# A change to a kernel

A Trainium2 kernel in raw Bass. Each change is traced through the code before it is run; then its result is given, and at the end why.

## The inputs

From the reference program:

~~~python
kernel_name = 'mk_adj_resnorm_d1_adj_r2_5f6a17'
_drawn_inputs = setup_inputs
def setup_inputs(seed: int=0):
    np.random.seed(seed)
    _w = jnp.asarray
    def _rec_inputs():
        import jax
        import jax.numpy as jnp
        _gk = jax.random.key(seed)
        x = -9.806e-05 + 1 * jax.random.normal(jax.random.fold_in(_gk, 1), (2048, 128), jnp.float32)
        _a = jax.random.bernoulli(jax.random.fold_in(_gk, 2), 0.00195312, (2048, 2048))
        _a = jnp.logical_or(_a, jnp.swapaxes(_a, -1, -2))
        _a = jnp.logical_or(_a, jnp.eye(2048, dtype=bool))
        _af = _a.astype(jnp.float32)
        _af = _af * jax.random.uniform(jax.random.fold_in(_gk, 3), (2048, 2048), jnp.float32, 0.05, 1)
        adj = _af
        return (x, adj)
    x, adj = _rec_inputs()
    def _L0_gnn_setup():
        import jax, jax.numpy as jnp
        import numpy as np
        N_NODE = 2048
        N_FEA_IN = 128
        N_FEA_OUT = 128
        key = jax.random.key(seed)
        k_x, k_a, k_w, k_att = jax.random.split(key, 4)
        stdv_w = 1.0 / np.sqrt(N_FEA_OUT)
        stdv_a = 1.0 / np.sqrt(2 * N_FEA_OUT)
        X = jax.random.normal(k_x, (N_NODE, N_FEA_IN), dtype=jnp.float32)
        A = jax.random.uniform(k_a, (N_NODE, N_NODE), dtype=jnp.float32)
        W = jax.random.uniform(k_w, (N_FEA_IN, N_FEA_OUT), minval=-stdv_w, maxval=stdv_w, dtype=jnp.float32)
        a = jax.random.uniform(k_att, (1, 2 * N_FEA_OUT), minval=-stdv_a, maxval=stdv_a, dtype=jnp.float32)
        return {'X': X, 'A': A, 'W': W, 'a': a}
    _L0_gnn_all = _L0_gnn_setup()
    _L0_gnn_in = {k: v for k, v in _L0_gnn_all.items() if k in ('W', 'a')}
    del _L0_gnn_all
    return {'x': x, 'adj': adj, 'L0_gnn_W': _L0_gnn_in['W'], 'L0_gnn_a': _L0_gnn_in['a']}
def setup_inputs(seed=0):
    import zlib
    import numpy as np
    out = dict(_drawn_inputs(seed))
    spreads = {}
    factors = {}
    for name, (base, spread) in spreads.items():
        noise = np.random.default_rng([zlib.crc32(name.encode()), seed]).standard_normal(out[name].shape)
        drawn = base * np.exp(spread * noise) if base else spread * noise
        out[name] = jnp.asarray(drawn.astype(out[name].dtype))
    for name, factor in factors.items():
        out[name] = (out[name] * factor).astype(out[name].dtype)
    return out
~~~

## The kernel

This version passes the check below. Parts that the changes do not touch are left out, as marked.

~~~python
import concourse.bass as bass
from concourse import mybir
from contextlib import ExitStack
import numpy as np
P = 128
W = 512
FEAT = 128
SLOPE = 0.01
EPS = 1e-5
NONE = 30000.0
TINY = 1e-18
NODES = 2048
NB = NODES // P
NS = 2 * NB - 1
BATCH = ((0, 8), (8, 16), (16, 20), (20, 24), (24, 28), (28, NS))
EARLY = 3
LOGS_AT = {1: 3, 5: 4, 9: 5}
EXPS_AT = {2: 3, 6: 4, 10: 5}
LOWS_AT = {3: 3, 7: 4, 11: 5}
WEIGHTS_AT = {0: 1, 4: 2, 8: 3}
CROW = 9
FLIGHT = 4
OWN_CASTS = 2
AHEAD = 3
LRING = 3
OWN = 11
LAG = 2
XG = 4
SUMS_AT = tuple((0,) if t == 0 else (1, 2) if t == 1 else (t,) if 3 <= t < 13 else (13, 14) if t == 13 else (15,) if t == 14 else () for t in range(NB))
R = 128
R2 = 96
DSCALE = 8 * float(np.log(2.0))
def constants():
    q = np.arange(P)
    b = (q % 32) // NB
    cols = [np.where(b == 0, 1.0 - SLOPE, 0.0), np.where(b == 0, q % NB, -(q % NB)), 1.0 - b, -1.0 * b]
    rows = np.concatenate([np.arange(NB) + NB - 1.0, np.arange(NS) * 1.0, np.arange(NB) * P + P - 1.0, np.arange(NB) * P])
    cst = np.concatenate([np.stack(cols, 1), np.broadcast_to(rows, (P, rows.size))], 1).astype(np.float32)
    before = (q[:, None] < q[None, :]).astype(np.float32)
    ids = np.stack(np.broadcast_arrays(P * np.arange(NB)[None, :], q[:, None]), 2).astype(np.float32)
    return cst, before, ids
def graph_attention_layernorm(nc, xT, x, adjT, w, wT, a2, cst, before, ids, out):
# ... lines 43 to 47 left out
    ALU = mybir.AluOpType
    ACT = mybir.ActivationFunctionType
    AX = mybir.AxisListType
    N = NODES
    NC = N // W
    H = N // 2
    NG = 3
    ctx = ExitStack()
    with ctx:
        def sb(name, shape, dt=F32):
            return ctx.enter_context(nc.sbuf_tensor(name, shape, dt))
        def sem(name):
            return ctx.enter_context(nc.semaphore(name))
        def dram(name, shape, dt=F32):
            return nc.dram_tensor(name, shape, dt, kind="Internal").ap()
        A = sb("A", [P, 2, NB, 2, H], F16)
        stage = sb("stage", [P, NG * H])
        rrow = sb("rrow", [P, N])
        crow = sb("crow", [P, N])
        D = sb("D", [P, 2, NS, P], F16)
        xws = sb("xws", [P, N])
# ... lines 69 to 72 left out
        E = sb("E", [P, NB, R], F16)
        wbias = sb("wbias", [P, NB])
        c99 = sb("c99", [P, NB])
# ... lines 76 to 86 left out
        ident = sb("ident", [P, P])
# ... lines 88 to 92 left out
        epst = sb("epst", [P, 2])
        rstd = rest
# ... lines 95 to 105 left out
        mv = spare[:, 768:768 + 2 * NB].rearrange("p (b v) -> p b v", v=2)
# ... lines 107 to 121 left out
        slot_hot = xws[0:NB, 480:480 + NS]
# ... lines 123 to 136 left out
        lz = [tmp[:, 0:H], tmp[:, H:N]]
        wx = [stage[:, 0:W]] + [zlate[:, :]] * 3
        xw_c = stage[:, N + FEAT:N + 2 * FEAT + 1]
        L_t = [stage[:, i * H:(i + 1) * H] for i in range(LRING)]
        BT = rrow
        Bn = crow[:, :].bitcast(F16).rearrange("p (b d f) -> p b d f", b=NB, d=2)
        B16 = D[:, :, :, :].rearrange("p a s j -> p (a s j)")[:, 0:2 * N].rearrange("p (b d f) -> p b d f", b=NB, d=2)
        HT = rrow
        xs = stage[:, 0:N]
# ... lines 146 to 148 left out
        def of_block(b):
            return (b // 3, b % 3 * (FEAT + 1)) if b < 12 else (5 + (b - 12) // 2, b % 2 * (FEAT + 1))
        ps = ctx.enter_context(nc.psum_tensor("ps", [P, 8, W], F32))
        num = [ps[:, c, :] for c in range(NC)]
        num2 = [ps[:, 2 * i:2 * i + 2, :].rearrange("p c w -> p (c w)") for i in range(2)]
        sum_bank = [2, 3, 6, 7]
        bt = [ps[:, NC + c, :] for c in range(NC)]
        names = """warm_sb p_rst rst_sb slot_hot p_slot in_w in_x0 in_x1 in_x2 in_x3 in_ws in_c p_wa wa_sb p_row p_col r_even r_odd rcol_sb ccol_sb p_xw xw_sb xw_out
            const ramp flags flags_used flags_sum own vals_r vals_c pv where hots p_place perm_r perm_c rs_ready cs_ready thr hot p_pre top p_top rowtop cmax crow_t crow_sb
            slots_ready mask_ready hi_done hi_dve lo_dve e_zero e_hi e_ready p_sums sums_hi sums_sb
            m_ready e_exp v d_z d_exp d_lo bias_ready w_exp w_hi w_lo num_ready
# ... lines 160 to 162 left out
        S = {n: sem(n) for n in names}
        block = ctx.enter_context(nc.Block())
        def wait_lo(engine, n):
            engine.wait_ge(S["lo_dve"], n + 1)
        def low_part(engine, n):
            h, b = divmod(n, NB)
            return engine.scalar_tensor_tensor(A[:, h, b, 1, :], raw[n], ecol[:, b:b + 1], A[:, h, b, 0, :], ALU.mult, ALU.subtract)
        def batch(i):
            s0, s1 = BATCH[i]
            z = zlate[:, 0:(s1 - s0) * P] if i >= 2 else tmp[:, i * H:(i + 1) * H]
            return (z, [D[:, d, s0:s1, :].rearrange("p s j -> p (s j)") for d in range(2)], s1)
        @block.sync
        def _(sp):
            sp.dma_start(wTs[:, :], wT).then_inc(S["in_w"], 16)
            sp.dma_start(a2s[:, :], a2).then_inc(S["in_w"], 16)
            for c in range(NC):
                sp.dma_start(xTs[:, c * W:(c + 1) * W], xT[:, c * W:(c + 1) * W]).then_inc(S[f"in_x{c}"], 16)
            sp.dma_start(ws[:, :], w).then_inc(S["in_ws"], 16)
            sp.dma_start(tri[:, :], before).then_inc(S["in_c"], 16)
            sp.dma_start(idt[:, :, :], ids).then_inc(S["in_c"], 16)
            sp.dma_start(cstt[:, :], cst).then_inc(S["in_c"], 16)
            sp.wait_ge(S["xw_sb"], 2)
            sp.dma_start(d_xw.rearrange("(b p) f -> p b f", p=P), stage[:, 0:N].rearrange("p (b f) -> p b f", b=NB)
                         ).then_inc(S["xw_out"], 16)
            sp.wait_ge(S["bt_added"], NB * NC)
            sp.dma_start(xs.rearrange("p (b f) -> p b f", b=NB), x.rearrange("(b p) f -> p b f", p=P)).then_inc(S["x_in"], 16)
            sp.wait_ge(S["b_out"], 16 * NB)
            for g in range(4):
                sp.dma_start(B16[:, 4 * g:4 * g + 4, :, :].rearrange("p b d f -> p b (d f)"),
                             d_b.rearrange("(b p) f -> p b f", p=P)[:, 4 * g:4 * g + 4, :]).then_inc(S[f"b_in{g}"], 16)
            for c in range(NC):
                sp.wait_ge(S["y_ready"], c + 1)
                sp.dma_start(out.rearrange("(b p) f -> p b f", p=P)[:, 4 * c:4 * c + 4, :],
                             y[:, 4 * c:4 * c + 4, :]).then_inc(S["stored"], 16)
            sp.wait_ge(S["stored"], 16 * NC)
        @block.gpsimd
        def _(pool):
            nc.gpsimd.memset(ident[:, :], 1.0).then_inc(S["const"], 1)
# ... lines 201 to 220 left out
            def values(i, col, n, done):
                nc.gpsimd.tensor_scalar(vals[:, i, :, 0:2], idt[:, :, :], 1.0 if i else 2.0, None, ALU.mult).then_inc(S["pv"], 1)
                nc.gpsimd.tensor_copy(vals[:, i, :, 2], col[:, :]).then_inc(S["pv"], 1)
                pool.wait_ge(S["pv"], n + 2)
                nc.gpsimd.tensor_tensor(left, col[:, :], vals[:, i, :, 2], ALU.subtract).then_inc(S["pv"], 1)
                pool.wait_ge(S["pv"], n + 3)
                nc.gpsimd.tensor_copy(vals[:, i, :, 3], left).then_inc(S["pv"], 1)
                pool.wait_ge(S["pv"], n + 4)
                nc.gpsimd.tensor_tensor(left, left, vals[:, i, :, 3], ALU.subtract).then_inc(S["pv"], 1)
                pool.wait_ge(S["pv"], n + 5)
                nc.gpsimd.tensor_copy(vals[:, i, :, 4], left).then_inc(S[done], 1)
# ... lines 232 to 238 left out
            def fetch(n):
                h, b = divmod(n, NB)
                if NB <= n < 2 * NB - 1:
                    wait_lo(pool, b + 1)
                nc.gpsimd.indirect_dma_start(
                    out=raw[n], out_offset=None, in_=rows,
                    in_offset=bass.IndirectOffsetOnAxis(ap=perm[:, 0, h, b:b + 1], axis=0)).then_inc(S[f"g{b}"], 16)
            for n in range(NB):
                if n >= FLIGHT:
                    pool.wait_ge(S[f"g{n - FLIGHT}"], 16)
                fetch(n)
            pool.wait_ge(S["perm_c"], 1)
            pool.wait_ge(S["xw_out"], 16)
            for b in range(NB):
# ... lines 253 to 258 left out
            for b in range(NB):
                if b % 4 == 0 and b != 4:
                    pool.wait_ge(S["b_lo"], max(b // 4, 1))
                nc.gpsimd.indirect_dma_start(
                    out=d_b, out_offset=bass.IndirectOffsetOnAxis(ap=ranku[:, b:b + 1], axis=0),
                    in_=Bn[:, b, :, :].rearrange("p d f -> p (d f)"), in_offset=None).then_inc(S["b_out"], 16)
        def transpose_back(pe, c):
            pe.wait_ge(S["ht_sb"], c + 1)
            for b in range(4 * c, 4 * c + 4):
                mm = nc.tensor.transpose(num[c][:, (b % 4) * P:(b % 4 + 1) * P], HT[:, b * P:(b + 1) * P], ident[:, :])
            mm.then_inc(S["h_t"], 1)
        @block.tensor
        def _(pe):
            def keep_warm(count, bank):
                for _ in range(count):
                    nc.tensor.matmul(ps[:, bank, :], sums[:, 0:P], sums[:, 0:W], start=True, stop=True)
# ... lines 275 to 277 left out
            nc.tensor.matmul(bt[0][:, 0:2], wTs[:, :], a2s[:, :], start=True, stop=True).then_inc(S["p_wa"], 1)
# ... lines 279 to 281 left out
            def rows_of(c):
                pe.wait_ge(S[f"in_x{c}"], 16)
                nc.tensor.matmul(num[c], wa[:, 1, :], xTs[:, c * W:(c + 1) * W], start=True, stop=True).then_inc(S["p_row"], 1)
            def columns_of_r():
                for b in range(NB):
                    if b % 4 == 0:
                        h, c = divmod(b // 4, 2)
                        pe.wait_ge(S["r_odd"] if c else S["r_even"], h + 1)
                    mm = nc.tensor.transpose(bt[3][:, 32 * b:32 * b + 32], rrow[0:32, b * P:(b + 1) * P], ident[0:32, 0:32])
                mm.then_inc(S["p_col"], 1)
            def rows_of_xw_c(b):
                bank, o = of_block(b)
                return nc.tensor.matmul(ps[:, bank, o:o + FEAT + 1], xTs[:, b * P:(b + 1) * P], xw_c, start=True, stop=True)
# ... lines 295 to 314 left out
            def place_sorted(i):
                for b in range(NB):
                    pe.wait_ge(S["hots"], i * NB + b + 1)
                    mm = nc.tensor.matmul(bt[1][:, 0:5 * NB], lowhot[:, b, :], moved[:, b, :, :].rearrange("p v h -> p (v h)"),
                                          start=(b == 0), stop=(b == NB - 1))
                mm.then_inc(S["p_place"], 1)
# ... lines 321 to 327 left out
            nc.tensor.transpose(num[0][0:NB, 0:P], rs[:, :], ident[:, :]).then_inc(S["p_rst"], 1)
# ... lines 329 to 341 left out
            nc.tensor.matmul(num[1][:, 0:NS], rst, slot_hot, start=True, stop=True).then_inc(S["p_slot"], 1)
            pe.wait_ge(S["e_hi"], 3)
            pe.wait_ge(S["e_ready"], 1)
            def add_sums(n):
                h, b = divmod(n, NB)
                wait_lo(pe, n)
                for c in range(2):
                    bank = sum_bank[2 * h + c]
                    nc.tensor.matmul(ps[0:R, bank, :], E[:, b, :], A[:, h, b, 0, c * W:(c + 1) * W],
                                     start=(b == 0), stop=False, skip_group_check=True)
                    mm = nc.tensor.matmul(ps[0:R2, bank, :], E[:, b, 0:R2], A[:, h, b, 1, c * W:(c + 1) * W],
                                          start=False, stop=(b == NB - 1), skip_group_check=True)
                if b == NB - 1:
                    mm.then_inc(S["p_sums"], 1)
            for n in range(NB):
                add_sums(n)
            pe.wait_ge(S["crow_sb"], 1)
            pe.wait_ge(S["w_lo"], 1)
            pe.wait_ge(S["d_lo"], 2)
            HW = W // 2
            def add_num(t):
                h, J = divmod(t, NB)
                bank = 2 * (t % 2)
                lo = pe.value_load(lohi[0:1, 0, J:J + 1], min_val=0, max_val=NB - 1)
                hi1 = pe.value_load(lohi[0:1, 1, J:J + 1], min_val=1, max_val=NB)
                if J == 0:
                    pe.wait_ge(S["sums_sb"], 2 * h + 2)
                if h == 0 and J % 4 == 0:
                    pe.wait_ge(S["w_lo"], J // 4 + 1)
                if h == 0 and J % 4 == 1:
                    pe.wait_ge(S["d_lo"], 3 + J // 4)
                if t >= 2:
                    pe.wait_ge(S["att_ready"], t - 1)
                for c in range(2):
                    o = h * H + c * W
                    nc.tensor.matmul(num[bank + c][:, 0:HW], wgt[0:R, J * P:(J + 1) * P], sums[0:R, o:o + HW],
                                     start=True, stop=False, skip_group_check=True)
                with pe.Fori(lo, hi1) as k:
                    slot = J + (NB - 1) - k
                    for d, a in ((0, 0), (0, 1), (1, 0)):
                        for c in range(2):
                            nc.tensor.matmul(num[bank + c], D[:, d, bass.ds(slot, 1), :], A[:, h, bass.ds(k, 1), a, c * W:(c + 1) * W],
                                             start=False, stop=False, skip_group_check=True)
                for c in range(2):
                    o = h * H + c * W + HW
                    mm = nc.tensor.matmul(num[bank + c][:, HW:W], wgt[0:R, J * P:(J + 1) * P], sums[0:R, o:o + HW],
                                          start=False, stop=True, skip_group_check=True)
                mm.then_inc(S["num_ready"], 1)
            def add_bt(t):
                h, J = divmod(t, NB)
                if h == 0 and J % XG == 0:
                    pe.wait_ge(S[f"xws_in{J // XG}"], 16 * XG)
                pe.wait_ge(S["att_ready"], t + 1)
                for c in range(2):
                    nc.tensor.matmul(bt[2 * h + c], xws[:, J * FEAT:(J + 1) * FEAT], L_t[t % LRING][:, c * W:(c + 1) * W],
                                     start=(J == 0), stop=(J == NB - 1)).then_inc(S["bt_added"], 1)
            def transpose_b(c, to):
                for b in range(4 * c, 4 * c + 4):
                    mm = nc.tensor.transpose(ps[:, to, (b % 4) * P:(b % 4 + 1) * P], BT[:, b * P:(b + 1) * P], ident[:, :])
                return mm
            for t in range(2 * NB):
                add_num(t)
                if t < NB:
                    for b in SUMS_AT[t]:
                        add_sums(NB + b)
                if t >= LAG:
                    add_bt(t - LAG)
                if t == NB + LAG + 1:
                    pe.wait_ge(S["bt0_sb"], 1)
                    transpose_b(0, NC)
                    transpose_b(1, NC + 1).then_inc(S["b_t0"], 1)
            for t in range(2 * NB - LAG, 2 * NB):
                add_bt(t)
            for c in (2, 3):
                pe.wait_ge(S["bt_sb" if c == 2 else "bt3_sb"], 1)
                transpose_b(c, c - 2).then_inc(S["b_t"], 1)
            for c in range(NC):
                for k in range(NB):
                    if c == 0 and k % 4 == 0:
                        pe.wait_ge(S[f"b_in{k // 4}"], 16)
                    if c and k == 5:
                        transpose_back(pe, c - 1)
                    for i, (d, a) in enumerate(((0, 0), (0, 1), (1, 0))):
                        mm = nc.tensor.matmul(bt[c], B16[:, k, d, :], A[:, c // 2, k, a, c % 2 * W:(c % 2 + 1) * W],
                                              start=(k == 0 and i == 0), stop=(k == NB - 1 and i == 2))
                mm.then_inc(S["ht"], 1)
            transpose_back(pe, NC - 1)
        @block.scalar
        def _(act):
            nc.scalar.preload_act_table_set("natural_log_exp_and_others")
# ... lines 432 to 458 left out
            def weights(g):
                if g:
                    act.wait_ge(S["d_lo"], g + 2)
                for j in range(4):
                    J = 4 * g + j
                    nc.scalar.activation(wx[g][:, j * P:(j + 1) * P], crow[:, J * P:(J + 1) * P], ACT.Exp, bias=wbias[:, J:J + 1],
                                         scale=cstt[:, 0:1]).then_inc(S["w_exp"], 1)
                act.wait_ge(S["w_exp"], 4 * (g + 1))
                nc.scalar.copy(wgt[:, g * W:(g + 1) * W], wx[g]).then_inc(S["w_hi"], 1)
            def high_part(n):
                act.wait_ge(S[f"g{n}"], 16)
                nc.scalar.activation(A[:, 0, n, 0, :], raw[n], ACT.Copy, scale=ecol[:, n:n + 1]).then_inc(S["hi_done"], 1)
# ... lines 471 to 479 left out
            def den_logs(i):
                z, _, s1 = batch(i)
                if i > 2:
                    act.wait_ge(S["w_lo"], i - 1)
                for s in range(BATCH[i][0], s1):
                    o = (s - BATCH[i][0]) * P
                    nc.scalar.activation(z[:, o:o + P], crow[:, bass.ds(jc[s], P)], ACT.Relu, bias=rslot[:, s:s + 1],
                                         scale=1.0 - SLOPE).then_inc(S["d_z"], 1)
            def den_exps(i):
                z, (hi16, _), s1 = batch(i)
                act.wait_ge(S["d_z"], s1)
                nc.scalar.activation(hi16, z, ACT.Exp, bias=sc[:, 5:6])
                nc.scalar.activation(z, z, ACT.Exp, bias=sc[:, 5:6]).then_inc(S["d_exp"], 1)
# ... lines 493 to 503 left out
            def split_sums(c):
                act.wait_ge(S["p_sums"], c // 2 + 1)
                nc.scalar.copy(sums[0:R, c * W:(c + 1) * W], ps[0:R, sum_bank[c], :]).then_inc(S["sums_hi"], 1)
            def leaky_row(t):
                h, J = divmod(t, NB)
                if t >= 2:
                    act.wait_ge(S["sub_done"], t - 1)
                nc.scalar.activation(lz[t % 2], rrow[:, h * H:(h + 1) * H], ACT.Relu, bias=c99[:, J:J + 1], scale=1.0 - SLOPE
                                     ).then_inc(S["lz_ready"], 1)
            for c in range(2):
                split_sums(c)
# ... lines 515 to 517 left out
            act.wait_ge(S["bias_ready"], 1)
            leaky_row(0)
            act.wait_ge(S["w_lo"], 1)
            for t in range(2 * NB):
                h, J = divmod(t, NB)
                L = L_t[t % LRING]
                act.wait_ge(S["num_ready"], t + 1)
                if t >= LRING:
                    act.wait_ge(S["bt_added"], 2 * (t - LRING + 1))
                nc.scalar.activation(L, num2[t % 2], ACT.Square, scale=1.0 / 256).then_inc(S["sq_done"], 1)
                act.wait_ge(S["sq_done"], t + 1)
                nc.scalar.activation(L, L, ACT.Ln, bias=epst[:, 1:2]).then_inc(S["ln_done"], 1)
                if t == NB + LAG + 2:
                    act.wait_ge(S["d_z"], NS)
                    act.wait_ge(S["w_exp"], NB)
                    act.wait_ge(S["b_t0"], 1)
                    nc.scalar.copy(Bn[:, 0:NB // 2, 0, :], ps[:, NC:NC + 2, :].rearrange("p c (b f) -> p (c b) f", f=FEAT)).then_inc(S["b0_sb"], 1)
                if t + 1 < 2 * NB:
                    leaky_row(t + 1)
                act.wait_ge(S["sub_done"], t + 1)
                nc.scalar.activation(L, L, ACT.Exp, bias=sc[:, 4:5]).then_inc(S["exp_done"], 1)
                if t in WEIGHTS_AT:
                    weights(WEIGHTS_AT[t])
                if t in LOGS_AT:
                    den_logs(LOGS_AT[t])
                if t in EXPS_AT:
                    den_exps(EXPS_AT[t])
                if t == NB - 2:
                    for c in (2, 3):
                        split_sums(c)
            def b_out(c):
                act.wait_ge(S["b_t"], c - 1)
                nc.scalar.copy(Bn[:, 4 * c:4 * c + 4, 0, :], num[c - 2].rearrange("p (b f) -> p b f", f=FEAT)).then_inc(S["b_sb"], 1)
            act.wait_ge(S["lz_ready"], 2 * NB)
            act.wait_ge(S["bt_added"], 4 * NB)
            nc.scalar.copy(BT[:, 3 * W:N], bt[3]).then_inc(S["bt3_sb"], 1)
            for c in (2, 3):
                b_out(c)
            for c in range(NC):
                act.wait_ge(S["ht"], c + 1)
                nc.scalar.copy(HT[:, c * W:(c + 1) * W], bt[c]).then_inc(S["ht_sb"], 1)
                act.wait_ge(S["var"], c + 1)
                nc.scalar.activation(rstd[:, 4 * c:4 * c + 4], mv[:, 4 * c:4 * c + 4, 1], ACT.Sqrt, bias=epst[:, 0:1]
                                     ).then_inc(S["std"], 1)
        @block.vector
        def _(dve):
            chain = [0]
            def link(ins):
                chain[0] += 1
                ins.then_inc(S["v"], 1)
                dve.wait_ge(S["v"], chain[0])
            V = nc.vector
            V.memset(sums[:, 0:W], 0.0).then_inc(S["warm_sb"], 1)
            dve.wait_ge(S["p_wa"], 1)
            V.tensor_copy(wa[:, :, :], bt[0][:, 0:2].unsqueeze(2).to_broadcast([P, 2, P])).then_inc(S["wa_sb"], 1)
            for c in (1, 3):
                dve.wait_ge(S["p_row"], c + 1)
                V.tensor_copy(rrow[:, c * W:(c + 1) * W], num[c]).then_inc(S["r_odd"], 1)
# ... lines 576 to 592 left out
            def mark_places(i, at):
                V.tensor_scalar(split[:, 1, :], at, P - 1, None, ALU.bitwise_and)
                link(V.tensor_scalar(split[:, 0, :], at, 7, None, ALU.logical_shift_right))
                V.tensor_copy(place[:, 1, :], split[:, 1, :])
                link(V.tensor_tensor(highhot, split[:, 0, :].unsqueeze(2).to_broadcast([P, NB, NB]),
                                     ramp16[:, 0:NB].unsqueeze(1).to_broadcast([P, NB, NB]), ALU.is_equal))
                dve.wait_ge(S["vals_c" if i else "vals_r"], 1)
                V.tensor_tensor(moved, highhot.unsqueeze(2).to_broadcast([P, NB, 5, NB]),
                                vals[:, i, :, :].unsqueeze(3).to_broadcast([P, NB, 5, NB]), ALU.mult)
                for b in range(NB):
                    V.tensor_scalar(lowhot[:, b, :], ramp16[:, 0:P], place[:, 1, b:b + 1], None, ALU.is_equal
                                    ).then_inc(S["hots"], 1)
# ... lines 605 to 618 left out
            V.tensor_copy(rcol[:, :], bt[3][:, 0:W:W // NB]).then_inc(S["rcol_sb"], 1)
# ... lines 620 to 669 left out
            def scales():
                rmax = sc[:, 7:8]
                link(V.tensor_tensor(sc[:, 2:3], rmax, sc[:, 2:3], ALU.add))
                link(V.tensor_scalar(sc[:, 3:4], sc[:, 2:3], 1.0 - SLOPE, 0.0, ALU.mult, ALU.max))
                V.tensor_scalar(sc[:, 4:5], sc[:, 3:4], -1.0, None, ALU.mult)
                link(V.tensor_scalar(sc[:, 5:6], sc[:, 3:4], -1.0, DSCALE, ALU.mult, ALU.add))
                link(V.scalar_tensor_tensor(sc[:, 6:7], rmax, cstt[:, 0:1], sc[:, 5:6], ALU.mult, ALU.add))
# ... lines 677 to 705 left out
                V.tensor_scalar(slot_hot, steps[0:NB, 1, :], cstt[0:NB, 1:2], None, ALU.is_equal).then_inc(S["slot_hot"], 1)
            def slot_values():
                dve.wait_ge(S["p_slot"], 1)
                V.tensor_copy(rslot[:, :], num[1][:, 0:NS]).then_inc(S["slots_ready"], 1)
            def den_halves(i):
                z, (hi16, lo16), _ = batch(i)
                dve.wait_ge(S["d_exp"], i + 1)
                V.tensor_tensor(lo16, z, hi16, ALU.subtract).then_inc(S["d_lo"], 1)
            def residual(n):
                if n < NB - OWN_CASTS:
                    dve.wait_ge(S["hi_done"], n + 1)
                else:
                    dve.wait_ge(S["hi_dve"], n - NB + OWN_CASTS + 1)
                low_part(V, n).then_inc(S["lo_dve"], 1)
            def high_part(n):
                h, b = divmod(n, NB)
                dve.wait_ge(S[f"g{b}"], 16 * (h + 1))
                if h:
                    wait_lo(dve, n - 1)
                V.tensor_scalar(A[:, h, b, 0, :], raw[n], ecol[:, b:b + 1], None, ALU.mult).then_inc(S["hi_dve"], 1)
# ... lines 726 to 729 left out
            def weights_low(g):
                dve.wait_ge(S["w_hi"], g + 1)
                V.tensor_tensor(wgt[64:R2, g * W:(g + 1) * W], wx[g][64:R2, :], wgt[64:R2, g * W:(g + 1) * W], ALU.subtract
                                ).then_inc(S["w_lo"], 1)
# ... lines 734 to 739 left out
            for n in range(NB - OWN_CASTS, NB):
                high_part(n)
                residual(n)
            weights_low(0)
            den_halves(1)
            V.tensor_scalar(c99[:, :], cs[:, :], 1.0 - SLOPE, None, ALU.mult).then_inc(S["bias_ready"], 1)
            def split_sums(c):
                dve.wait_ge(S["sums_hi"], c + 1)
                V.tensor_tensor(sums[32:64, c * W:(c + 1) * W], ps[32:64, sum_bank[c], :], sums[32:64, c * W:(c + 1) * W],
                                ALU.subtract).then_inc(S["sums_sb"], 1)
            for c in range(2):
                split_sums(c)
            den_halves(2)
            for b in range(AHEAD):
                high_part(NB + b)
                residual(NB + b)
            for t in range(2 * NB):
                h, J = divmod(t, NB)
                L = L_t[t % LRING]
                dve.wait_ge(S["lz_ready"], t + 1)
                dve.wait_ge(S["ln_done"], t + 1)
                V.tensor_tensor(L, lz[t % 2], L, ALU.subtract).then_inc(S["sub_done"], 1)
                if t - 1 in WEIGHTS_AT:
                    weights_low(WEIGHTS_AT[t - 1])
                if h == 0 and 1 <= J and AHEAD + J - 1 < NB:
                    residual(NB + AHEAD + J - 1)
                dve.wait_ge(S["exp_done"], t + 1)
                V.scalar_tensor_tensor(L, num2[t % 2], 1.0 / 256, L, ALU.mult, ALU.mult).then_inc(S["att_ready"], 1)
                if t == NB + LAG:
                    dve.wait_ge(S["bt_added"], 2 * NB)
                    V.tensor_copy(BT[:, 0:H], ps[:, NC:NC + 2, :].rearrange("p c w -> p (c w)")).then_inc(S["bt0_sb"], 1)
                if t == NB + LAG + 2:
                    dve.wait_ge(S["b0_sb"], 1)
                    V.tensor_tensor(Bn[:, 0:NB // 2, 1, :], ps[:, NC:NC + 2, :].rearrange("p c (b f) -> p (c b) f", f=FEAT),
                                    Bn[:, 0:NB // 2, 0, :], ALU.subtract).then_inc(S["b_lo"], 1)
                if t in LOWS_AT:
                    den_halves(LOWS_AT[t])
                if h == 0 and AHEAD + J < NB:
                    high_part(NB + AHEAD + J)
                if t == NB - 2:
                    for c in (2, 3):
                        split_sums(c)
            dve.wait_ge(S["bt_added"], 4 * NB - 1)
            V.tensor_copy(BT[:, H:H + W], bt[2]).then_inc(S["bt_sb"], 1)
            for c in (2, 3):
                dve.wait_ge(S["b_sb"], c - 1)
                V.tensor_tensor(Bn[:, 4 * c:4 * c + 4, 1, :], num[c - 2].rearrange("p (b f) -> p b f", f=FEAT), Bn[:, 4 * c:4 * c + 4, 0, :],
                                ALU.subtract).then_inc(S["b_lo"], 1)
            dve.wait_ge(S["x_in"], 16)
            dve.wait_ge(S["b_out"], 16 * NB)
            for c in range(NC):
                dve.wait_ge(S["h_t"], c + 1)
                blocks = range(4 * c, 4 * c + 4)
                yc = y[:, 4 * c:4 * c + 4, :].rearrange("p b f -> p (b f)")
                link(V.tensor_tensor(yc, xs[:, c * W:(c + 1) * W], num[c], ALU.add))
                for b in blocks:
                    i = V.bn_stats(stats[:, b, :], y[:, b, :])
                link(i)
                for b in blocks:
                    i = V.bn_aggr(mv[:, b, :], stats[:, b, :])
                i.then_inc(S["var"], 1)
                dve.wait_ge(S["std"], c + 1)
                link(V.reciprocal(rstd[:, 4 * c:4 * c + 4], rstd[:, 4 * c:4 * c + 4]))
                for b in blocks:
                    i = V.tensor_scalar(y[:, b, :], y[:, b, :], mv[:, b, 0:1], rstd[:, b:b + 1], ALU.subtract, ALU.mult)
                i.then_inc(S["y_ready"], 1)
def kernel(x, adj, L0_gnn_W, L0_gnn_a):
# ... lines 807 to 809 left out
    cst, before, ids = constants()
# ... lines 811 to 822 left out
    args = [nc.dram_tensor(n, v.shape, mybir.dt.from_np(v.dtype), kind="ExternalInput").ap() for n, v in arrays.items()]
    args.append(nc.dram_tensor("out", x.shape, mybir.dt.float32, kind="ExternalOutput").ap())
# ... lines 825 to 828 left out
~~~

## The check

Each version is built for the chip and then run in the instruction-level simulator with its race detector on. The run must end, and the outputs must be finite and agree with the reference within bounds. A version can fail by a data race, a semaphore race, a deadlock, NaN or inf, wrong values, a read of memory that it has not written, or a refusal by the build. The simulator fills memory that was never written with NaN and refuses most reads of bytes that still belong to an earlier tile.

## Change 1, to the kernel above

~~~diff
--- before.py
+++ after.py
@@ -14,19 +14,25 @@
 NS = 2 * NB - 1
 BATCH = ((0, 8), (8, 16), (16, 20), (20, 24), (24, 28), (28, NS))
 EARLY = 3
-LOGS_AT = {1: 3, 5: 4, 9: 5}
-EXPS_AT = {2: 3, 6: 4, 10: 5}
+LOGS_AT = {2: 3, 5: 4, 9: 5}
+EXPS_AT = {3: 3, 6: 4, 10: 5}
 LOWS_AT = {3: 3, 7: 4, 11: 5}
-WEIGHTS_AT = {0: 1, 4: 2, 8: 3}
+WEIGHTS_AT = {1: 1, 4: 2, 8: 3}
 CROW = 9
-FLIGHT = 4
+IDLE_FROM = 11
 OWN_CASTS = 2
-AHEAD = 3
+CAST_AT = ((1,), (2,), (3,), (4, 5), (6,), (7, 8), (9,), (10, 11), (12,), (13,), (14,), (15,))
 LRING = 3
 OWN = 11
 LAG = 2
 XG = 4
-SUMS_AT = tuple((0,) if t == 0 else (1, 2) if t == 1 else (t,) if 3 <= t < 13 else (13, 14) if t == 13 else (15,) if t == 14 else () for t in range(NB))
+SUMS_AT = ((0,), (), (1,), (2,), (3,), (4, 5), (6,), (7, 8), (9,), (10, 11), (12,), (13,), (14,), (15,), (), ())
+HALVED = NB - 1
+LAST = 2 * NB + NB - HALVED
+ITEMS = ([(t // NB, t % NB, 0, 2) for t in range(NB + HALVED)]
+         + [(1, J, c, 1) for c in range(2) for J in range(HALVED, NB)])
+FULL = NB + HALVED
+PARTS = ((0, 4), (4, 4), (8, 4), (12, 2), (14, 2))
 R = 128
 R2 = 96
 DSCALE = 8 * float(np.log(2.0))
@@ -153,7 +159,7 @@
         num2 = [ps[:, 2 * i:2 * i + 2, :].rearrange("p c w -> p (c w)") for i in range(2)]
         sum_bank = [2, 3, 6, 7]
         bt = [ps[:, NC + c, :] for c in range(NC)]
-        names = """warm_sb p_rst rst_sb slot_hot p_slot in_w in_x0 in_x1 in_x2 in_x3 in_ws in_c p_wa wa_sb p_row p_col r_even r_odd rcol_sb ccol_sb p_xw xw_sb xw_out
+        names = """b_late warm_sb p_rst rst_sb slot_hot p_slot in_w in_x0 in_x1 in_x2 in_x3 in_ws in_c p_wa wa_sb p_row p_col r_even r_odd rcol_sb ccol_sb p_xw xw_sb xw_out
             const ramp flags flags_used flags_sum own vals_r vals_c pv where hots p_place perm_r perm_c rs_ready cs_ready thr hot p_pre top p_top rowtop cmax crow_t crow_sb
             slots_ready mask_ready hi_done hi_dve lo_dve e_zero e_hi e_ready p_sums sums_hi sums_sb
             m_ready e_exp v d_z d_exp d_lo bias_ready w_exp w_hi w_lo num_ready
@@ -167,6 +173,16 @@
         def low_part(engine, n):
             h, b = divmod(n, NB)
             return engine.scalar_tensor_tensor(A[:, h, b, 1, :], raw[n], ecol[:, b:b + 1], A[:, h, b, 0, :], ALU.mult, ALU.subtract)
+        def added_upto(t):
+            return 2 * min(t, FULL) + max(0, t - FULL)
+        def num_of(t):
+            return num2[t % 2] if t < FULL else num[t % 4]
+        def att_before(t):
+            if t < FULL:
+                return t - 1
+            return FULL if t % 4 // 2 == (FULL - 1) % 2 else FULL - 1
+        def wide(t):
+            return W * ITEMS[t][3]
         def batch(i):
             s0, s1 = BATCH[i]
             z = zlate[:, 0:(s1 - s0) * P] if i >= 2 else tmp[:, i * H:(i + 1) * H]
@@ -186,15 +202,15 @@
                          ).then_inc(S["xw_out"], 16)
             sp.wait_ge(S["bt_added"], NB * NC)
             sp.dma_start(xs.rearrange("p (b f) -> p b f", b=NB), x.rearrange("(b p) f -> p b f", p=P)).then_inc(S["x_in"], 16)
-            sp.wait_ge(S["b_out"], 16 * NB)
+            sp.wait_ge(S["b_out"], 16 * (NB - 2))
+            sp.wait_ge(S["b_late"], 32)
             for g in range(4):
                 sp.dma_start(B16[:, 4 * g:4 * g + 4, :, :].rearrange("p b d f -> p b (d f)"),
                              d_b.rearrange("(b p) f -> p b f", p=P)[:, 4 * g:4 * g + 4, :]).then_inc(S[f"b_in{g}"], 16)
-            for c in range(NC):
-                sp.wait_ge(S["y_ready"], c + 1)
-                sp.dma_start(out.rearrange("(b p) f -> p b f", p=P)[:, 4 * c:4 * c + 4, :],
-                             y[:, 4 * c:4 * c + 4, :]).then_inc(S["stored"], 16)
-            sp.wait_ge(S["stored"], 16 * NC)
+            for i, (b, n) in enumerate(PARTS):
+                sp.wait_ge(S["y_ready"], i + 1)
+                sp.dma_start(out.rearrange("(b p) f -> p b f", p=P)[:, b:b + n, :], y[:, b:b + n, :]).then_inc(S["stored"], 16)
+            sp.wait_ge(S["stored"], 16 * len(PARTS))
         @block.gpsimd
         def _(pool):
             nc.gpsimd.memset(ident[:, :], 1.0).then_inc(S["const"], 1)
@@ -244,8 +260,6 @@
                     out=raw[n], out_offset=None, in_=rows,
                     in_offset=bass.IndirectOffsetOnAxis(ap=perm[:, 0, h, b:b + 1], axis=0)).then_inc(S[f"g{b}"], 16)
             for n in range(NB):
-                if n >= FLIGHT:
-                    pool.wait_ge(S[f"g{n - FLIGHT}"], 16)
                 fetch(n)
             pool.wait_ge(S["perm_c"], 1)
             pool.wait_ge(S["xw_out"], 16)
@@ -261,11 +275,18 @@
                     pool.wait_ge(S["b_lo"], max(b // 4, 1))
                 nc.gpsimd.indirect_dma_start(
                     out=d_b, out_offset=bass.IndirectOffsetOnAxis(ap=ranku[:, b:b + 1], axis=0),
-                    in_=Bn[:, b, :, :].rearrange("p d f -> p (d f)"), in_offset=None).then_inc(S["b_out"], 16)
-        def transpose_back(pe, c):
-            pe.wait_ge(S["ht_sb"], c + 1)
-            for b in range(4 * c, 4 * c + 4):
-                mm = nc.tensor.transpose(num[c][:, (b % 4) * P:(b % 4 + 1) * P], HT[:, b * P:(b + 1) * P], ident[:, :])
+                    in_=Bn[:, b, :, :].rearrange("p d f -> p (d f)"), in_offset=None).then_inc(S["b_out" if b < NB - 2 else "b_late"], 16)
+        def h_sum(i):
+            return bt[i % NC][:, 0:PARTS[i][1] * P]
+        def h_back(i):
+            return num[i % NC][:, 0:PARTS[i][1] * P]
+        def transpose_back(pe, i):
+            pe.wait_ge(S["ht_sb"], i + 1)
+            if i >= NC:
+                pe.wait_ge(S["var"], i - NC + 1)
+            b0, n = PARTS[i]
+            for b in range(n):
+                mm = nc.tensor.transpose(h_back(i)[:, b * P:(b + 1) * P], HT[:, (b0 + b) * P:(b0 + b + 1) * P], ident[:, :])
             mm.then_inc(S["h_t"], 1)
         @block.tensor
         def _(pe):
@@ -355,13 +376,17 @@
                     mm.then_inc(S["p_sums"], 1)
             for n in range(NB):
                 add_sums(n)
+                if n >= IDLE_FROM:
+                    for _ in range(4):
+                        nc.tensor.matmul(num[0], E[:, 0, :], A[:, 0, 0, 0, 0:W], start=True, stop=True)
             pe.wait_ge(S["crow_sb"], 1)
             pe.wait_ge(S["w_lo"], 1)
             pe.wait_ge(S["d_lo"], 2)
             HW = W // 2
             def add_num(t):
-                h, J = divmod(t, NB)
-                bank = 2 * (t % 2)
+                h, J, c0, nc_ = ITEMS[t]
+                bank = (2 * (t % 2) if t < FULL else t % 4) - c0
+                cols = range(c0, c0 + nc_)
                 lo = pe.value_load(lohi[0:1, 0, J:J + 1], min_val=0, max_val=NB - 1)
                 hi1 = pe.value_load(lohi[0:1, 1, J:J + 1], min_val=1, max_val=NB)
                 if J == 0:
@@ -371,61 +396,66 @@
                 if h == 0 and J % 4 == 1:
                     pe.wait_ge(S["d_lo"], 3 + J // 4)
                 if t >= 2:
-                    pe.wait_ge(S["att_ready"], t - 1)
-                for c in range(2):
+                    pe.wait_ge(S["att_ready"], att_before(t))
+                for c in cols:
                     o = h * H + c * W
                     nc.tensor.matmul(num[bank + c][:, 0:HW], wgt[0:R, J * P:(J + 1) * P], sums[0:R, o:o + HW],
                                      start=True, stop=False, skip_group_check=True)
                 with pe.Fori(lo, hi1) as k:
                     slot = J + (NB - 1) - k
                     for d, a in ((0, 0), (0, 1), (1, 0)):
-                        for c in range(2):
+                        for c in cols:
                             nc.tensor.matmul(num[bank + c], D[:, d, bass.ds(slot, 1), :], A[:, h, bass.ds(k, 1), a, c * W:(c + 1) * W],
                                              start=False, stop=False, skip_group_check=True)
-                for c in range(2):
+                for c in cols:
                     o = h * H + c * W + HW
                     mm = nc.tensor.matmul(num[bank + c][:, HW:W], wgt[0:R, J * P:(J + 1) * P], sums[0:R, o:o + HW],
                                           start=False, stop=True, skip_group_check=True)
                 mm.then_inc(S["num_ready"], 1)
             def add_bt(t):
-                h, J = divmod(t, NB)
+                h, J, c0, nc_ = ITEMS[t]
                 if h == 0 and J % XG == 0:
                     pe.wait_ge(S[f"xws_in{J // XG}"], 16 * XG)
                 pe.wait_ge(S["att_ready"], t + 1)
-                for c in range(2):
-                    nc.tensor.matmul(bt[2 * h + c], xws[:, J * FEAT:(J + 1) * FEAT], L_t[t % LRING][:, c * W:(c + 1) * W],
+                for c in range(c0, c0 + nc_):
+                    nc.tensor.matmul(bt[2 * h + c], xws[:, J * FEAT:(J + 1) * FEAT], L_t[t % LRING][:, (c - c0) * W:(c - c0 + 1) * W],
                                      start=(J == 0), stop=(J == NB - 1)).then_inc(S["bt_added"], 1)
             def transpose_b(c, to):
                 for b in range(4 * c, 4 * c + 4):
                     mm = nc.tensor.transpose(ps[:, to, (b % 4) * P:(b % 4 + 1) * P], BT[:, b * P:(b + 1) * P], ident[:, :])
                 return mm
-            for t in range(2 * NB):
+            for t in range(LAST):
                 add_num(t)
                 if t < NB:
                     for b in SUMS_AT[t]:
                         add_sums(NB + b)
                 if t >= LAG:
                     add_bt(t - LAG)
-                if t == NB + LAG + 1:
+                if t == NB + LAG + 2:
                     pe.wait_ge(S["bt0_sb"], 1)
                     transpose_b(0, NC)
                     transpose_b(1, NC + 1).then_inc(S["b_t0"], 1)
-            for t in range(2 * NB - LAG, 2 * NB):
-                add_bt(t)
-            for c in (2, 3):
-                pe.wait_ge(S["bt_sb" if c == 2 else "bt3_sb"], 1)
-                transpose_b(c, c - 2).then_inc(S["b_t"], 1)
-            for c in range(NC):
+            add_bt(LAST - 2)
+            pe.wait_ge(S["b_lo"], 1)
+            pe.wait_ge(S["bt_sb"], 1)
+            transpose_b(2, NC).then_inc(S["b_t"], 1)
+            add_bt(LAST - 1)
+            pe.wait_ge(S["bt3_sb"], 1)
+            transpose_b(3, NC + 1).then_inc(S["b_t"], 1)
+            pe.wait_ge(S["b_out"], 16 * (NB - 2))
+            keep_warm(18, 2)
+            for p, (b0, n) in enumerate(PARTS):
+                c, o = b0 // 4, b0 % 4 * P
                 for k in range(NB):
-                    if c == 0 and k % 4 == 0:
+                    if p == 0 and k % 4 == 0:
                         pe.wait_ge(S[f"b_in{k // 4}"], 16)
-                    if c and k == 5:
-                        transpose_back(pe, c - 1)
+                    if p and k == 5:
+                        transpose_back(pe, p - 1)
                     for i, (d, a) in enumerate(((0, 0), (0, 1), (1, 0))):
-                        mm = nc.tensor.matmul(bt[c], B16[:, k, d, :], A[:, c // 2, k, a, c % 2 * W:(c % 2 + 1) * W],
+                        mm = nc.tensor.matmul(h_sum(p), B16[:, k, d, :], A[:, c // 2, k, a, c % 2 * W + o:c % 2 * W + o + n * P],
                                               start=(k == 0 and i == 0), stop=(k == NB - 1 and i == 2))
                 mm.then_inc(S["ht"], 1)
-            transpose_back(pe, NC - 1)
+            transpose_back(pe, len(PARTS) - 1)
         @block.scalar
         def _(act):
             nc.scalar.preload_act_table_set("natural_log_exp_and_others")
@@ -505,10 +535,11 @@
                 act.wait_ge(S["p_sums"], c // 2 + 1)
                 nc.scalar.copy(sums[0:R, c * W:(c + 1) * W], ps[0:R, sum_bank[c], :]).then_inc(S["sums_hi"], 1)
             def leaky_row(t):
-                h, J = divmod(t, NB)
+                h, J, c0, _ = ITEMS[t]
                 if t >= 2:
                     act.wait_ge(S["sub_done"], t - 1)
-                nc.scalar.activation(lz[t % 2], rrow[:, h * H:(h + 1) * H], ACT.Relu, bias=c99[:, J:J + 1], scale=1.0 - SLOPE
+                o = h * H + c0 * W
+                nc.scalar.activation(lz[t % 2][:, 0:wide(t)], rrow[:, o:o + wide(t)], ACT.Relu, bias=c99[:, J:J + 1], scale=1.0 - SLOPE
                                      ).then_inc(S["lz_ready"], 1)
             for c in range(2):
                 split_sums(c)
@@ -518,21 +549,27 @@
             act.wait_ge(S["bias_ready"], 1)
             leaky_row(0)
             act.wait_ge(S["w_lo"], 1)
-            for t in range(2 * NB):
-                h, J = divmod(t, NB)
-                L = L_t[t % LRING]
+            def b_out(c):
+                act.wait_ge(S["b_t"], c - 1)
+                nc.scalar.copy(Bn[:, 4 * c:4 * c + 4, 0, :], bt[c - 2].rearrange("p (b f) -> p b f", f=FEAT)).then_inc(S["b_sb"], 1)
+            for t in range(LAST):
+                J = ITEMS[t][1]
+                L = L_t[t % LRING][:, 0:wide(t)]
                 act.wait_ge(S["num_ready"], t + 1)
                 if t >= LRING:
-                    act.wait_ge(S["bt_added"], 2 * (t - LRING + 1))
-                nc.scalar.activation(L, num2[t % 2], ACT.Square, scale=1.0 / 256).then_inc(S["sq_done"], 1)
+                    act.wait_ge(S["bt_added"], added_upto(t - LRING + 1))
+                nc.scalar.activation(L, num_of(t), ACT.Square, scale=1.0 / 256).then_inc(S["sq_done"], 1)
                 act.wait_ge(S["sq_done"], t + 1)
                 nc.scalar.activation(L, L, ACT.Ln, bias=epst[:, 1:2]).then_inc(S["ln_done"], 1)
-                if t == NB + LAG + 2:
+                if t == NB - 2:
+                    for c in (2, 3):
+                        split_sums(c)
+                if t == NB + LAG + 3:
                     act.wait_ge(S["d_z"], NS)
                     act.wait_ge(S["w_exp"], NB)
                     act.wait_ge(S["b_t0"], 1)
                     nc.scalar.copy(Bn[:, 0:NB // 2, 0, :], ps[:, NC:NC + 2, :].rearrange("p c (b f) -> p (c b) f", f=FEAT)).then_inc(S["b0_sb"], 1)
-                if t + 1 < 2 * NB:
+                if t + 1 < LAST:
                     leaky_row(t + 1)
                 act.wait_ge(S["sub_done"], t + 1)
                 nc.scalar.activation(L, L, ACT.Exp, bias=sc[:, 4:5]).then_inc(S["exp_done"], 1)
@@ -542,23 +579,16 @@
                     den_logs(LOGS_AT[t])
                 if t in EXPS_AT:
                     den_exps(EXPS_AT[t])
-                if t == NB - 2:
-                    for c in (2, 3):
-                        split_sums(c)
-            def b_out(c):
-                act.wait_ge(S["b_t"], c - 1)
-                nc.scalar.copy(Bn[:, 4 * c:4 * c + 4, 0, :], num[c - 2].rearrange("p (b f) -> p b f", f=FEAT)).then_inc(S["b_sb"], 1)
-            act.wait_ge(S["lz_ready"], 2 * NB)
+            b_out(2)
+            act.wait_ge(S["lz_ready"], LAST)
             act.wait_ge(S["bt_added"], 4 * NB)
             nc.scalar.copy(BT[:, 3 * W:N], bt[3]).then_inc(S["bt3_sb"], 1)
-            for c in (2, 3):
-                b_out(c)
-            for c in range(NC):
-                act.wait_ge(S["ht"], c + 1)
-                nc.scalar.copy(HT[:, c * W:(c + 1) * W], bt[c]).then_inc(S["ht_sb"], 1)
-                act.wait_ge(S["var"], c + 1)
-                nc.scalar.activation(rstd[:, 4 * c:4 * c + 4], mv[:, 4 * c:4 * c + 4, 1], ACT.Sqrt, bias=epst[:, 0:1]
-                                     ).then_inc(S["std"], 1)
+            b_out(3)
+            for i, (b, n) in enumerate(PARTS):
+                act.wait_ge(S["ht"], i + 1)
+                nc.scalar.copy(HT[:, b * P:(b + n) * P], h_sum(i)).then_inc(S["ht_sb"], 1)
+                act.wait_ge(S["var"], i + 1)
+                nc.scalar.activation(rstd[:, b:b + n], mv[:, b:b + n, 1], ACT.Sqrt, bias=epst[:, 0:1]).then_inc(S["std"], 1)
         @block.vector
         def _(dve):
             chain = [0]
@@ -740,8 +770,8 @@
             for n in range(NB - OWN_CASTS, NB):
                 high_part(n)
                 residual(n)
+            den_halves(1)
             weights_low(0)
-            den_halves(1)
             V.tensor_scalar(c99[:, :], cs[:, :], 1.0 - SLOPE, None, ALU.mult).then_inc(S["bias_ready"], 1)
             def split_sums(c):
                 dve.wait_ge(S["sums_hi"], c + 1)
@@ -750,56 +780,64 @@
             for c in range(2):
                 split_sums(c)
             den_halves(2)
-            for b in range(AHEAD):
-                high_part(NB + b)
-                residual(NB + b)
-            for t in range(2 * NB):
-                h, J = divmod(t, NB)
-                L = L_t[t % LRING]
+            high_part(NB + 0)
+            residual(NB)
+            def b_low(c):
+                dve.wait_ge(S["b_sb"], c - 1)
+                V.tensor_tensor(Bn[:, 4 * c:4 * c + 4, 1, :], bt[c - 2].rearrange("p (b f) -> p b f", f=FEAT), Bn[:, 4 * c:4 * c + 4, 0, :],
+                                ALU.subtract).then_inc(S["b_lo"], 1)
+            def bt_back(c):
+                dve.wait_ge(S["bt_added"], added_upto(FULL + (NB - HALVED) * (c - 1)))
+                V.tensor_copy(BT[:, c * W:(c + 1) * W], bt[c]).then_inc(S["bt_sb"], 1)
+            for t in range(LAST):
+                h, J = ITEMS[t][0:2]
+                L = L_t[t % LRING][:, 0:wide(t)]
                 dve.wait_ge(S["lz_ready"], t + 1)
                 dve.wait_ge(S["ln_done"], t + 1)
-                V.tensor_tensor(L, lz[t % 2], L, ALU.subtract).then_inc(S["sub_done"], 1)
+                V.tensor_tensor(L, lz[t % 2][:, 0:wide(t)], L, ALU.subtract).then_inc(S["sub_done"], 1)
+                if t == NB - 2:
+                    for c in (2, 3):
+                        split_sums(c)
                 if t - 1 in WEIGHTS_AT:
                     weights_low(WEIGHTS_AT[t - 1])
-                if h == 0 and 1 <= J and AHEAD + J - 1 < NB:
-                    residual(NB + AHEAD + J - 1)
+                if 1 <= t <= len(CAST_AT):
+                    residual(NB + CAST_AT[t - 1][-1])
+                if t == LAST - 1:
+                    bt_back(2)
                 dve.wait_ge(S["exp_done"], t + 1)
-                V.scalar_tensor_tensor(L, num2[t % 2], 1.0 / 256, L, ALU.mult, ALU.mult).then_inc(S["att_ready"], 1)
+                V.scalar_tensor_tensor(L, num_of(t), 1.0 / 256, L, ALU.mult, ALU.mult).then_inc(S["att_ready"], 1)
                 if t == NB + LAG:
                     dve.wait_ge(S["bt_added"], 2 * NB)
                     V.tensor_copy(BT[:, 0:H], ps[:, NC:NC + 2, :].rearrange("p c w -> p (c w)")).then_inc(S["bt0_sb"], 1)
-                if t == NB + LAG + 2:
+                if t == NB + LAG + 3:
                     dve.wait_ge(S["b0_sb"], 1)
                     V.tensor_tensor(Bn[:, 0:NB // 2, 1, :], ps[:, NC:NC + 2, :].rearrange("p c (b f) -> p (c b) f", f=FEAT),
                                     Bn[:, 0:NB // 2, 0, :], ALU.subtract).then_inc(S["b_lo"], 1)
                 if t in LOWS_AT:
                     den_halves(LOWS_AT[t])
-                if h == 0 and AHEAD + J < NB:
-                    high_part(NB + AHEAD + J)
-                if t == NB - 2:
-                    for c in (2, 3):
-                        split_sums(c)
-            dve.wait_ge(S["bt_added"], 4 * NB - 1)
-            V.tensor_copy(BT[:, H:H + W], bt[2]).then_inc(S["bt_sb"], 1)
-            for c in (2, 3):
-                dve.wait_ge(S["b_sb"], c - 1)
-                V.tensor_tensor(Bn[:, 4 * c:4 * c + 4, 1, :], num[c - 2].rearrange("p (b f) -> p b f", f=FEAT), Bn[:, 4 * c:4 * c + 4, 0, :],
-                                ALU.subtract).then_inc(S["b_lo"], 1)
+                if t < len(CAST_AT):
+                    for b in CAST_AT[t]:
+                        if b > CAST_AT[t][0]:
+                            residual(NB + b - 1)
+                        high_part(NB + b)
+            b_low(2)
+            b_low(3)
             dve.wait_ge(S["x_in"], 16)
-            dve.wait_ge(S["b_out"], 16 * NB)
-            for c in range(NC):
-                dve.wait_ge(S["h_t"], c + 1)
-                blocks = range(4 * c, 4 * c + 4)
-                yc = y[:, 4 * c:4 * c + 4, :].rearrange("p b f -> p (b f)")
-                link(V.tensor_tensor(yc, xs[:, c * W:(c + 1) * W], num[c], ALU.add))
+            dve.wait_ge(S["b_out"], 16 * (NB - 2))
+            dve.wait_ge(S["b_late"], 32)
+            for p, (b0, n) in enumerate(PARTS):
+                dve.wait_ge(S["h_t"], p + 1)
+                blocks = range(b0, b0 + n)
+                yp = y[:, b0:b0 + n, :].rearrange("p b f -> p (b f)")
+                link(V.tensor_tensor(yp, xs[:, b0 * P:(b0 + n) * P], h_back(p), ALU.add))
                 for b in blocks:
                     i = V.bn_stats(stats[:, b, :], y[:, b, :])
                 link(i)
                 for b in blocks:
                     i = V.bn_aggr(mv[:, b, :], stats[:, b, :])
                 i.then_inc(S["var"], 1)
-                dve.wait_ge(S["std"], c + 1)
-                link(V.reciprocal(rstd[:, 4 * c:4 * c + 4], rstd[:, 4 * c:4 * c + 4]))
+                dve.wait_ge(S["std"], p + 1)
+                link(V.reciprocal(rstd[:, b0:b0 + n], rstd[:, b0:b0 + n]))
                 for b in blocks:
                     i = V.tensor_scalar(y[:, b, :], y[:, b, :], mv[:, b, 0:1], rstd[:, b:b + 1], ALU.subtract, ALU.mult)
                 i.then_inc(S["y_ready"], 1)
~~~

### Trace

1. The hunks, in order.
   - Constants: LOGS_AT, EXPS_AT and WEIGHTS_AT shift. FLIGHT and AHEAD go. IDLE_FROM, CAST_AT, ITEMS, PARTS are new, with HALVED=15, LAST=33, FULL=31.
   - Names: semaphore `b_late`, helpers `added_upto`, `num_of`, `att_before`, `wide`.
   - sync: waits on `b_out` 224 plus `b_late` 32; five stores.
   - gpsimd: gathers unthrottled; the last two scatters count on `b_late`.
   - PE: idle matmuls on bank 0; the final J split into two half items; transposes to banks 4, 5; `keep_warm(18, 2)`; five output parts.
   - ACT: half-width rows, `split_sums` moved, `b_out` reads `bt`.
   - DVE: `den_halves(1)` before `weights_low(0)`, new cast schedule, `bt_back`, `b_low`, parts.

2. Weights and denominators.
   - `weights(1)` at t=1 waits `d_lo`≥3, which `den_halves(2)` gives before the DVE loop. `weights_low(1)` runs at DVE t=2, making `w_lo`=2.
   - `den_logs(3)` at ACT t=2 overwrites `zlate` after `w_lo`≥2. It sits after the Exp that needs `sub_done`≥3, and DVE issues `weights_low(1)` right after that sub, so no cycle forms.
   - `den_exps(3)` at t=3 feeds `den_halves(3)` at DVE t=3, after `att_ready`: `d_lo`=4. PE J=5 asks 4, J=4 asks `w_lo`≥2. Slot 20 first occurs at J=5.
   - Groups 2 and 3 keep their times: `d_lo` 5 at t=7, 6 at t=11; `w_lo` 3 at t=5, 4 at t=9.
   - The swap of `den_halves(1)` with `weights_low(0)` leaves both before `bias_ready`. The ACT prologue that feeds them is partly left out; the printed `den_exps(1)` and `weights(0)` bodies wait on nothing from DVE.

3. Gathers without FLIGHT. Could a second gather on `g{b}` start while the first is in flight?
   - `fetch(16+b)` does `wait_lo(pool, b + 1)`, so `lo_dve`≥b+2. Residual b lies behind that, and its high part waited `g{b}`≥16.
   - n=31 has no `wait_lo` of its own, but n=30 required `lo_dve`≥16, past residual 15. If the calls come in rising order (the loop is left out) the counts stay separated.
   - Destinations: the definition of `raw` is left out. `if h: wait_lo(dve, n - 1)` and the fetch wait together fit sixteen separate first-half slots. The old FLIGHT wait was on gather completion, not on a consumer, so it did not protect a reused slot.

4. Second-half casts.
   - Before the loop: high 16, residual 16, `lo_dve`=17. At t=0 high 17; t=1 residual 17, high 18; t=3 residual 19, high 20, residual 20, high 21; t=4 residual 21, high 22; t=12 residual 31.
   - Each high(n) follows residual n-1 on DVE with `wait_lo(dve, n - 1)`. `hi_dve` is n-13 at each n, in step.
   - PE `SUMS_AT`: t=2 needs residual 17 (DVE t=1), t=5 needs 20 and 21 (t=3, t=4), t=7 needs 23 and 24 (t=5, t=6), t=13 needs 31 (t=12). From PE, DVE t-1 needs `num_ready`=t and earlier `bt_added` counts, all already issued. No deadlock.
   - ACT `split_sums(2..3)` at t=14 finds `p_sums`=2 from PE t=13. DVE's share at t=14 comes after its sub; `sums_sb`=4 precedes PE t=16. Banks 6 and 7 are retaken only by `add_bt(16)`.

5. Idle matmuls: `nc.tensor.matmul(num[0], E[:, 0, :], A[:, 0, 0, 0, 0:W]...)` for n=11..15.
   - Operands are fp16 [128,128] and [128,512], both written: `e_ready`/`e_hi` and `wait_lo(pe, 11)` cover them. The open sums groups sit in banks 2 and 3.
   - Does some engine still read bank 0? The printed `p_rst` transpose there feeds `rst`, which the `p_slot` matmul already consumed. `p_slot` uses bank 1.
   - `pe.wait_ge(S["crow_sb"], 1)` stands after this loop; what bank it frees is in left-out lines. Residual 11 waits `hi_done`≥12, so an ACT or DVE read issued before those instructions is ordered. The position of the crow copy is not shown, and CROW=9 is below 11. This is left as a risk, not a finding.
   - `add_num(0)` then starts with `start=True`; the Trainium skill's PSUM page states that this clears the written bits of the whole bank, so the idle results do not leak in.

6. Half items.
   - t=31 is (1,15,0,1): bank 3, `att_before`: 31%4//2=1, (FULL-1)%2=0, so it waits 30, the reader t=29 of banks 2, 3.
   - t=32 is (1,15,1,1): `bank`=0-1=-1, c=1 gives `num[0]`; it waits 31, the reader t=30 of banks 0, 1. `num_of` gives `num[3]` and `num[0]`: matched.
   - `bt_added`: 62 after t=30, 63, 64. ACT t=31 waits 58, t=32 waits 60; both cover the L slot three back. `add_bt` slices L from `(c - c0) * W`=0, matching `wide`=512. `leaky_row(32)` reads 1536:2048.
   - `bt_back(2)` waits 63, produced by `add_bt(31)`, which needs `att_ready`≥32, already given. It overwrites rrow columns 1024:1536 after `lz_ready`≥33, so no Relu still reads them.

7. B transposes.
   - PE t=20 waits `bt0_sb` from DVE t=18; ACT t=21 reads banks 4, 5; DVE t=21 subtracts, `b_lo`=1. PE waits `b_lo`≥1 before `transpose_b(2, NC)`.
   - `bt_sb`, then `b_t`=1, then ACT `b_out(2)`; PE's `add_bt(32)` makes 64, `bt3_sb`, `b_t`=2 into bank 5. `b_low(2)`, `b_low(3)` bring `b_lo` to 3.
   - Pool waits 1, 2, 3 at b=0, 8, 12. `b_out` ends at 14·16=224, `b_late` at 32: every wait asks for the full total, so the DMA page's warning about partial counts is met.

8. Output parts.
   - Does part 0 overwrite bank 4 before DVE read it? PE waited `b_out`≥224, and block 12 needed `b_lo`≥3. Closed. `keep_warm` writes bank 2, last read at t=29.
   - B16 overlays D only after both scatter waits, which follow the last D matmul through `b_t`.
   - Part 3 takes A columns 512:768, part 4 768:1024. Part 4 reuses `bt[0]` after `ht_sb`≥1 (`transpose_back(0)` in part 1) and `num[0]` after `var`≥1. Stores total 80, matching `16 * len(PARTS)`.
   - ACT at part i waits `var`, which needs PE's transpose at k=5 of the next part; PE needs only `ht_sb` there. No ring closes.

9. Every printed handover closes. The riskiest new access is the idle write to bank 0 before `crow_sb`; the printed line bounding it is `wait_lo(pe, n)` at n=11, through `hi_done`≥12. The forecast is a pass, with the unseen bank of the crow copy, or a left-out use of a removed constant, as the remaining doubt.

Verdict before the run: it passes the check (chance of passing: 79 in 100).

### Result

The version passed the check. It also gave the right result on a Trainium2 chip.

## Why change 1 passed

A near version failed with a data race:

~~~text
PsumBankConflict: PSUM bank conflict (core 0): PE WRITE(ps) and the earlier Activation READ(ps) both use PSUM bank 0, partitions 0-31, and nothing orders them: the earlier instruction is Activation instruction #226 and engine PE is only synchronized with Activation instructions through #225.
Prior Instruction I-4407 : ACT Activation wait:S[bt_added]>=56 out=[dt.float32@stage_set:[[3072, 128], [1, 1024]]] in=[dt.float32@ps_set:[[4096, 128], [1, 1024]], 0, 0.00390625, 0] func=ActivationFunctionType.Square  update:S[sq_done]++1
[cut]
~~~

From that version to this one:

~~~diff
--- before.py
+++ after.py
@@ -178,4 +178,8 @@
         def num_of(t):
             return num2[t % 2] if t < FULL else num[t % 4]
+        def att_before(t):
+            if t < FULL:
+                return t - 1
+            return FULL if t % 4 // 2 == (FULL - 1) % 2 else FULL - 1
         def wide(t):
             return W * ITEMS[t][3]
@@ -393,5 +397,5 @@
                     pe.wait_ge(S["d_lo"], 3 + J // 4)
                 if t >= 2:
-                    pe.wait_ge(S["att_ready"], t - 1 if t < FULL else FULL - 1 + (t - FULL) // 2 if t < FULL + 4 else t - 3)
+                    pe.wait_ge(S["att_ready"], att_before(t))
                 for c in cols:
                     o = h * H + c * W
~~~

The tightest place is item t=32, `(1, 15, 1, 1)`, which writes `num[0]`. Under `num2[t % 2]`, t=30 was the last to use banks 0 and 1, and ACT's `Square` and DVE's `scalar_tensor_tensor` still read them. `att_before(32)` compares 32%4//2=0 with (31-1)%2=0, returns 31, and PE waits `att_ready`≥31. DVE increments that after `exp_done`≥31, and ACT raises `exp_done` behind the `Square` of t=30 in its FIFO queue. For t=31, in bank 3, the function returns 30, which covers t=29.

The near version's expression gave `FULL - 1 + (t - FULL) // 2`: 30 for t=31, and also 30 for t=32, one short. In the message, `bt_added`>=56 equals `added_upto(28)`, so the reader is the `Square` of t=30. It is #226, while PE was ordered only through #225, likely the Exp of t=29. The writer's instruction is cut; it is likely the first matmul of t=32 in bank 0.

The deciding rule comes from the message and the PSUM page: two engines may not touch one bank and quadrant unordered. The page calls such a collision a chip error. The near version on a chip: not run.

The trace in hindsight. The forecast was right. Step 6 decided it: it computed that t=32 uses `num[0]` and "waits 31, the reader t=30 of banks 0, 1", exactly the value the near version missed by one. Steps 3 and 5 rested on left-out lines: the layout of `raw`, the order of the later fetch calls, and the bank behind `crow_sb`. The pass settles those doubts for the simulator's check, and the separate chip run gave the right result. Step 9 ranked the idle write to bank 0 as riskiest, while the near version broke at the handover step 6 had closed.

To carry over. When a loop's last items are split so that PSUM bank rotation changes from pairs to single banks, list each transitional item's bank and its last reader, and check that the wait count covers that reader.
